# A change to a kernel

A Trainium2 kernel in raw Bass. Each change is traced through the code before it is run; then its result is given, and at the end why.

## The inputs

From the reference program:

~~~python
kernel_name = 'mk_hybrid_d1_jaxref_r8_64b8ea'
~~~

The reference program's inputs, by name, type and shape:

~~~text
L0_attn_a_embeddings: float32 [8, 512, 128]
L0_attn_a_W_Q: float32 [128, 128]
L0_attn_a_W_K: float32 [128, 128]
L0_attn_a_W_V: float32 [128, 128]
L0_attn_b_ln1_w: float32 [128]
L0_attn_b_ln1_b: float32 [128]
L0_attn_b_ln2_w: float32 [128]
L0_attn_b_ln2_b: float32 [128]
L0_attn_b_att_tmk: float32 [1, 1, 128]
L0_attn_b_att_tmv: float32 [1, 1, 128]
L0_attn_b_att_tmr: float32 [1, 1, 128]
L0_attn_b_time_decay: float32 [128]
L0_attn_b_time_first: float32 [128]
L0_attn_b_Wk: float32 [128, 128]
L0_attn_b_Wv: float32 [128, 128]
L0_attn_b_Wr: float32 [128, 128]
L0_attn_b_Wo: float32 [128, 128]
L0_attn_b_ffn_tmk: float32 [1, 1, 128]
L0_attn_b_ffn_tmr: float32 [1, 1, 128]
L0_attn_b_Wkey: float32 [512, 128]
L0_attn_b_Wrec: float32 [128, 128]
L0_attn_b_Wval: float32 [128, 512]
L0_ffn_Wg: float32 [128, 32]
L0_ffn_W1: float32 [32, 128, 64]
L0_ffn_W2: float32 [32, 64, 128]
L0_ffn_W3: float32 [32, 128, 64]
L0_ffn_Ws1: float32 [128, 128]
L0_ffn_Ws2: float32 [128, 128]
L0_ffn_Ws3: float32 [128, 128]
~~~

## The kernel

This version passes the check below. Parts that the changes do not touch are left out, as marked.

~~~python
from contextlib import ExitStack
from typing import NamedTuple
import concourse.bass as bass
from concourse import mybir
ALU = mybir.AluOpType
ACT = mybir.ActivationFunctionType
AX_X = mybir.AxisListType.X
F32 = mybir.dt.float32
F32R = mybir.dt.float32r
BF16 = mybir.dt.bfloat16
P = 128
B = 8
S = 512
D = 128
T = S // P
E = 32
H = 64
TOP_K = 4
CAPACITY = 4 * (B * S * TOP_K) // E
PAIRS = E * H // P
# ... lines 21 to 93 left out
EPS = 1e-5
SCALE = 1.0 / float(D) ** 0.5
MASKED = -1.0e30
NEVER = -1.0e38
# ... lines 98 to 115 left out
def hybrid_kernel(nc, x_in, att_mats, mats, key_in, vecs, w_gate, w1_in, w3_in, w2_in, x_out):
    with ExitStack() as ctx:
        def sb(name, shape, dt=F32):
            return ctx.enter_context(nc.sbuf_tensor(name, shape, dt))
# ... lines 120 to 125 left out
        x_sb = sb("x_sb", [P, B, T, D])
        am = sb("am", [P, 3, D])
        mt = sb("mt", [P, N_MATS, D])
        vec = sb("vec", [P, 11])
        wg = sb("wg", [P, E])
# ... lines 131 to 139 left out
        qk_m = sb("qk_m", [P, D])
        ident = sb("ident", [P, P])
        ident_b = sb("ident_b", [P, P], BF16)
        causal_b = sb("causal_b", [P, P], BF16)
        tri_b = sb("tri_b", [P, P], BF16)
        ones_b = sb("ones_b", [P, P], BF16)
# ... lines 146 to 169 stand in the diff
        r_sum = sb("r_sum", [P, T])
        r_ri = sb("r_ri", [P, T])
        r_p = sb("r_p", [P, T, E])
        r_top = sb("r_top", [P, T, 8])
        r_rep = sb("r_rep", [P, T, E + TOP_K])
        r_sel = sb("r_sel", [P, T, E], BF16)
        r_ws = sb("r_ws", [P, T, E])
        r_w = sb("r_w", [P, T * E])
        r_carry = sb("r_carry", [P, E])
        r_wT = sb("r_wT", [P, S])
# ... lines 180 to 190 left out
        t_u = sb("t_u", [P, T, D])
# ... lines 192 to 198 left out
        t_pp = sb("t_pp", [P, 1 + S])
        t_aa = sb("t_aa", [P, 1 + S])
        t_bb = sb("t_bb", [P, 1 + S])
# ... lines 202 to 205 left out
        t_u2 = sb("t_u2", [P, T, D])
# ... lines 207 to 210 left out
        t_hn = t_ri[:, :].rearrange("p (t d) -> p t d", t=T)
        w2_stage = f_kk[:, :, :].rearrange("p a (b c) -> p (a b) c", c=P)
        f_hn, f_h, f_d, f_xk, f_xr = a_xn, a_xT, a_g, a_p, a_pT
        f_g = a_p[:, :]
        f_tr = wide(a_v[:, :, :])
# ... lines 216 to 223 stand in the diff
        pq = bank("pq")
        pu, pv = bank("pu"), bank("pv")
        u_scratch = nc.dram_tensor("u_scratch", [KEPT, P, S], F32, kind="Internal").ap()
        w_scratch = nc.dram_tensor("w_scratch", [2 * B, GROUPS, GP, 2, S], F32, kind="Internal").ap()
# ... lines 228 to 234 stand in the diff
            "m_hl_dve m_hl_pool m_y m_ys m_yT m_x in_w2f u_out u_in "
            "t_stats t_mvs t_ve t_rstd t_nm t_hn t_tr t_h t_d t_xk t_kps t_vps t_rps t_k t_v t_r t_pp t_a0 t_a1 t_qq t_b0 t_b1 "
            "t_expa t_expb t_ev t_n2 t_aa t_bb t_n1 t_d1 t_den t_num t_ri t_y t_rw t_ops t_u t_u2 "
            "f_stats f_mvs f_ve f_rstd f_nm f_hn f_tr f_h f_d f_xk f_xh f_xl f_key f_rk f_kk f_rec f_zero f_tr2 f_kv f_g f_x "
            "out_done stats_seen"
        ).split()
        sig = {n: sem("s_" + n) for n in names}
# ... lines 242 to 297 left out
        def split_low(eng, g, p, signal):
            at = halves_at(g, p)
            eng.wait_ge(sig["m_hh"], split_units.index(UNITS * g + p) + 1)
            eng.tensor_tensor(m_hl[:, at, :], hidden(g, p), m_hh[:, at, :].bitcast(F32), ALU.subtract)\
               .then_inc(sig[signal], 1)
        def chunk(c):
            return x_sb[:, c, :, :]
        def att_places(n, i):
            if n > 0:
                return pv, a_p, pu, a_pT, pu
            return ((pv, a_p, pb[0], a_pT, pu), (pa[0], m_th[:, 0, :], pb[1], m_v[:, 0, :], pv),
                    (pa[1], m_th[:, 1, :], py, m_v[:, 1, :], pb[0]))[i]
# ... lines 310 to 317 left out
        def out_bank(it):
            return pq if it.begin is None and it.cmix is None else pv
# ... lines 320 to 329 left out
        def router_bank(cmix):
            return pq if cmix is None else pv
        @block.sync
        def _(sp):
            sp.dma_start(chunk(0), xv[0]).then_inc(sig["in_x0"], 16)
            sp.dma_start(w_stage[:, 0:PAIRS, :], w1_in).then_inc(sig["in_w1"], 16)
            sp.dma_start(w_stage[:, PAIRS:2 * PAIRS, :], w3_in).then_inc(sig["in_w3"], 16)
            sp.dma_start(chunk(1), xv[1]).then_inc(sig["in_x1"], 16)
# ... lines 338 to 343 left out
            for c in range(2, B):
                sp.dma_start(chunk(c), xv[c]).then_inc(sig["in_xr"], 16)
            def keep(it):
# ... lines 347 to 351 left out
                if it.out is not None and it.out < KEPT:
                    sp.wait_ge(sig["t_u2"], it.out + 1)
                    sp.dma_start(u_scratch[it.out], wide(t_u[:, :, :])).then_inc(sig["u_out"], 16)
            def spread_weights(q):
                sp.wait_ge(sig["r_wT"], q + 1)
                rows = w_scratch[q].rearrange("j a h s -> (j a h) s")
                if q == 0:
                    sp.dma_start(rows, r_wT[0:E, :]).then_inc(sig["w_out"], 16)
                else:
                    sp.dma_start(rows.rearrange("e (t s) -> (e t) s", t=T), r_wT[:, 0:P]).then_inc(sig["w_out"], 16)
# ... lines 362 to 376 left out
            def store(c):
                sp.wait_ge(sig["m_x"], B + c + 1)
                sp.dma_start(ov[c], chunk(c)).then_inc(sig["out_done"], 16)
# ... lines 380 to 386 left out
            for h in range(2):
                tiles = slice(T // 2 * h, T // 2 * (h + 1))
                sp.wait_ge(sig["m_x"], 2 * B + h)
                sp.dma_start(ov[B - 1][:, tiles, :], x_sb[:, B - 1, tiles, :]).then_inc(sig["out_done"], 16)
            sp.wait_ge(sig["out_done"], 16 * (B + 1))
        @block.gpsimd
        def _(pool):
# ... lines 394 to 398 left out
            pool.memset(minus_half[:, :], -0.5).then_inc(sig["c_pool"], 1)
# ... lines 400 to 409 left out
                               pattern=[[P, GP], [1, P]], channel_multiplier=-H).then_inc(sig["c_pool"], 1)
            pool.wait_ge(sig["c_pool"], 12)
            pool.affine_select(out=spread[:, :, :], in_=spread[:, :, :], compare_op=ALU.is_ge, fill=0.0, base=H - 1,
# ... lines 413 to 419 stand in the diff
                if g == 0 and p < SPREAD:
                    return
                if g == 0 and p == SPREAD:
# ... lines 423 to 427 left out
                pool.tensor_tensor(hidden(g, p), gated(g, p), m_wb[:, p % (GRING * GP), :],
                                   ALU.mult).then_inc(sig["m_h"], 1)
            def att_step(n, slot):
                if slot == (4, 9, 3, 0, 9, 15, 14, 14)[n]:
                    rsqrt(a_rs[:, :], a_ve[:, :], "a_vedone", n + 1, "a_rstd")
# ... lines 433 to 438 stand in the diff
                    pool.tensor_tensor(m_xl[:, q % 2, :], r_xT[:, :], m_xh[:, q % 2, :].bitcast(F32),
                                       ALU.subtract).then_inc(sig["m_xl"], 1)
            def weights_step(slot):
# ... lines 442 to 466 left out
            def low_quarter(i, low, src, high, made):
                part = quarter(i)
                pool.wait_ge(sig["c_w"], made)
                pool.tensor_tensor(low[:, part, :], src[:, part, :], high[:, part, :].bitcast(F32),
# ... lines 471 to 477 stand in the diff
                if slot == (27, 26, 28, 19, 32, 31, 25, 28)[m]:
                    pool.wait_ge(sig["t_pp"], m + 1)
                    pool.tensor_tensor(t_ea[:, 1, :], t_k[:, :], t_pp[:, 1:1 + S], ALU.subtract).then_inc(sig["t_a1"], 1)
                if slot == (28, 26, 26, 24, 31, 32, 31, 27)[m]:
                    pool.wait_ge(sig["t_qq"], m + 1)
                    pool.tensor_tensor(t_eb[:, 0, :], t_pp[:, 0:S], maxima(m), ALU.subtract).then_inc(sig["t_b0"], 1)
                if slot == (32, 30, 34, 33, 51, 40, 44, 37)[m]:
                    pool.wait_ge(sig["t_expa"], m + 1)
                    pool.tensor_tensor(t_ev[:, :], t_ea[:, 1, :], t_v[:, :], ALU.mult).then_inc(sig["t_ev"], 1)
                if slot == (33, 44, 33, 34, 44, 52, 46, 29)[m]:
                    pool.wait_ge(sig["t_expb"], m + 1)
                    pool.tensor_tensor(t_n2[:, :], t_eb[:, 1, :], t_v[:, :], ALU.mult).then_inc(sig["t_n2"], 1)
            def channel_step(m, slot):
                if slot == (40, 43, 42, 38, 37, 45, 51, 35)[m]:
                    kept(pool, m)
                    pool.tensor_tensor(wide(chunk(m)), wide(chunk(m)), wide(t_u2[:, :, :]), ALU.add)\
                        .then_inc(sig["f_x"], 1)
                if slot == (16, 20, 17, 18, 17, 25, 7, 16)[m]:
                    rsqrt(a_rs[:, :], a_ve[:, :], "f_ve", m + 1, "f_rstd")
# ... lines 497 to 526 left out
        @block.scalar
        def _(act):
            act.dma_start(am[:, :, :], att_mats).then_inc(sig["in_am"], 16)
            act.dma_start(vec[:, :], vecs).then_inc(sig["in_vec"], 16)
# ... lines 531 to 537 stand in the diff
                if not (isinstance(k, int) and k < 2):
                    act.wait_ge(sig["m_v"], k if p == 0 else k - 1)
                if not by_tanh(g, p):
                    ins = act.activation(m_th[:, p % 2, :], pa[p % 2][:, :], ACT.Silu)
                else:
                    ins = act.activation(m_th[:, p % 2, :], pa[p % 2][:, :], ACT.Tanh, scale=0.5)
                ins.then_inc(sig["m_th"], 1)
            def att_step(n, slot):
                if slot == (0, 9, 15, 14, 26, 21, 25, 27)[n]:
                    if n > 0:
                        act.wait_ge(sig["a_sh"], n)
                        act.wait_ge(sig["a_tr"], n)
                        normalise(a_xn, chunk(n), a_rs, a_sh, "a_xn")
                if slot == (0, 9, 17, 17, 28, 28, 29, 29)[n]:
                    act.wait_ge(sig["a_tr"], n + 1)
                    if n == 1:
                        act.wait_ge(sig["a_s"], 3)
                    act.activation(a_xT[:, 0:S], pu[:, :], ACT.Copy).then_inc(sig["a_xT"], 1)
                if slot == (0, 11, 23, 26, 30, 33, 31, 35)[n]:
                    act.wait_ge(sig["a_gps"], n + 1)
                    act.activation(a_g[:, :], pv[:, :], ACT.Copy).then_inc(sig["a_g"], 1)
                if slot == (3, 16, 32, 29, 35, 36, 36, 36)[n]:
                    act.wait_ge(sig["a_vps"], n + 1)
                    act.activation(wide(a_v[:, :, :]), pu[:, :], ACT.Copy).then_inc(sig["a_v"], 1)
# ... lines 562 to 573 left out
            def att_exp(n, i, tiles, at):
                act.wait_ge(sig["a_nm"], 3 * n + i + 1)
                scored, prob = att_places(n, i)[:2]
                if n > 0:
# ... lines 578 to 584 stand in the diff
                turned, dst = att_places(n, i)[2:4]
                act.activation(dst[:, 0:P * blocks], turned[:, 0:P * blocks], ACT.Copy).then_inc(sig["a_pTs"], 1)
            def pro_step(q, slot, cmix):
                if slot == (8, 23, 20, 15, 19, 19, 19, 22, 15, 22, 17, 16, 20, 21, 22, 13)[q]:
                    vectors_loaded()
                    if q > 0:
                        act.wait_ge(sig["r_nm"], q)
                        normalise(r_xn, chunk(sequence(q)), r_rs, r_nm, "r_xn")
                if slot == (13, 26, 25, 22, 24, 23, 21, 24, 22, 24, 19, 25, 22, 29, 31, 16)[q]:
                    act.wait_ge(sig["r_tr"], q + 1)
                    wait(act, "t_n2", begun(q - 1))
                    act.activation(r_xT[:, :], router_bank(cmix)[:, :], ACT.Copy).then_inc(sig["r_xT"], 1)
                if slot == (16, 26, 27, 22, 24, 24, 23, 25, 23, 25, 21, 25, 23, 29, 31, 18)[q]:
                    act.activation(m_xh[:, q % 2, :], router_bank(cmix)[:, :], ACT.Copy).then_inc(sig["m_xh"], 1)
                if slot == (20, 30, 30, 26, 30, 32, 24, 30, 26, 30, 25, 27, 25, 33, 33, 19)[q]:
                    act.wait_ge(sig["r_lg"], q + 1)
                    act.activation(r_ex[:, :, 0:E], r_lg[:, :, :], ACT.Exp).then_inc(sig["r_ex"], 1)
                if slot == (31, 44, 43, 42, 43, 42, 42, 48, 42, 45, 45, 45, 41, 48, 43, 33)[q]:
                    act.wait_ge(sig["r_wTps"], q + 1)
                    wait(act, "w_out", 16 * q)
                    if q == 0:
                        act.activation(r_wT[0:E, :], pq[0:E, :], ACT.Copy).then_inc(sig["r_wT"], 1)
                    else:
                        act.activation(r_wT[:, 0:P], pq[:, 0:P], ACT.Copy).then_inc(sig["r_wT"], 1)
            def time_begin(m, slot, q):
# ... lines 610 to 621 stand in the diff
                                   scale=vec[:, LN1_W:LN1_W + 1]).then_inc(sig["t_h"], 1)
                if slot == (26, 26, 28, 26, 28, 30, 26, 31)[m]:
                    act.wait_ge(sig["t_kps"], m + 1)
                    act.wait_ge(sig["r_tr"], q + 1)
                    act.activation(t_k[:, :], pq[:, :], ACT.Copy).then_inc(sig["t_k"], 1)
                if slot == (28, 32, 33, 30, 34, 41, 33, 34)[m]:
# ... lines 628 to 630 left out
                    act.activation(t_v[:, :], pq[:, :], ACT.Copy).then_inc(sig["t_v"], 1)
                if slot == (39, 35, 39, 37, 44, 44, 41, 36)[m]:
                    act.wait_ge(sig["t_rps"], m + 1)
                    act.activation(t_r[:, :], pq[:, :], ACT.Tanh, scale=0.5).then_inc(sig["t_r"], 1)
# ... lines 635 to 642 left out
            def channel_step(m, slot):
                if slot == (27, 37, 27, 35, 29, 36, 33, 34)[m]:
                    act.wait_ge(sig["f_xk"], 2 * m + 1)
                    act.activation(f_xh[:, :], f_xk[:, :], ACT.Copy).then_inc(sig["f_xh"], 1)
                if slot == (22, 28, 22, 28, 22, 32, 17, 25)[m]:
                    act.wait_ge(sig["f_nm"], m + 1)
                    normalise(f_hn, t_u2, a_rs, f_nm, "f_hn")
                if slot == (23, 35, 23, 32, 22, 34, 19, 32)[m]:
                    act.wait_ge(sig["f_tr"], m + 1)
                    act.activation(f_h[:, 1:1 + S], pu[:, :], ACT.Identity, bias=vec[:, LN2_B:LN2_B + 1],
                                   scale=vec[:, LN2_W:LN2_W + 1]).then_inc(sig["f_h"], 1)
                if slot == (31, 40, 34, 37, 33, 39, 38, 39)[m]:
                    relu_square(m, 0, pv)
                if slot == (36, 41, 35, 42, 33, 39, 34, 42)[m]:
                    act.wait_ge(sig["f_rec"], m + 1)
                    act.activation(f_tr, pu[:, :], ACT.Tanh, scale=0.5).then_inc(sig["f_tr2"], 1)
                if slot == (35, 41, 38, 43, 35, 43, 40, 42)[m]:
                    relu_square(m, 1, pv)
                if slot == (45, 42, 45, 43, 43, 45, 44, 42)[m]:
                    relu_square(m, 2, pu)
                if slot == (45, 43, 45, 47, 43, 46, 45, 43)[m]:
                    relu_square(m, 3, pv)
# ... lines 665 to 671 left out
            def normalise(dst, src, rs, nm, signal):
                for t in range(T):
                    ins = act.activation(dst[:, t, :], src[:, t, :], ACT.Identity, bias=nm[:, t:t + 1],
                                         scale=rs[:, t:t + 1])
                ins.then_inc(sig[signal], 1)
            def split_high(g, p):
# ... lines 678 to 687 left out
                act.activation(m_hh[:, halves_at(g, p), :], hidden(g, p), ACT.Copy).then_inc(sig["m_hh"], 1)
            def out_copy(g):
# ... lines 690 to 692 left out
                act.activation(m_y[:, :], py[:, :], ACT.Copy).then_inc(sig["m_ys"], 1)
# ... lines 694 to 726 left out
            for h in range(2):
                half = slice(S // 2 * h, S // 2 * (h + 1))
                act.activation(m_y[:, half], py[:, half], ACT.Copy).then_inc(sig["m_ys"], 1)
        @block.tensor
        def _(pe):
            def keep_clock(n):
                for _ in range(n):
                    pe.matmul(pq[:, :].rearrange("p (t d) -> p t d", t=T), ones_b[:, :],
                              ones_b[:, :].unsqueeze(1).broadcast_to([P, T, P]), start=True, stop=True)
# ... lines 736 to 739 left out
            pe.matmul(pv[:, 0:D], am[:, 0, :], am[:, 1, :], start=True, stop=True).then_inc(sig["c_qkm_ps"], 1)
            keep_clock(FILL[1])
            def turn(ps, src, signal, by_tile=None):
# ... lines 743 to 746 left out
                ins.then_inc(sig[signal], 1)
# ... lines 748 to 812 left out
            def out_turn(g, ps, q=None):
# ... lines 814 to 816 left out
                if q is not None:
                    pe.wait_ge(sig["r_wT"], q)
# ... lines 819 to 821 left out
            def att_step(n, slot, n_chunk, n_chunk_in_pv):
                if slot == (0, 8, 19, 19, 28, 29, 28, 30)[n]:
                    if n == 1:
                        keep_clock(FILL[2])
                    if n > 0:
                        pe.wait_ge(sig["a_xn"], T + n)
                    if n == 1:
                        pe.wait_ge(sig["a_add"], 3)
                    turn(pu, a_xn, "a_tr", "a_xn" if n == 0 else None)
                if slot == (0, 8, 23, 22, 32, 34, 30, 33)[n]:
                    if n < 2:
                        keep_clock(FILL[3 + n])
                    pe.wait_ge(sig["c_qkm"], 1)
                    pe.wait_ge(sig["a_xT"], n + 1)
                    if n_chunk is not None and n_chunk_in_pv:
                        pe.wait_ge(sig["m_x"], n_chunk)
                    pe.matmul(pv[:, :], qk_m[:, :], a_xT[:, 0:S], start=True, stop=True).then_inc(sig["a_gps"], 1)
                if slot == (1, 11, 26, 22, 33, 34, 30, 33)[n]:
# ... lines 840 to 842 left out
                    ins.then_inc(sig["a_vps"], 1)
                if slot == (0, 14, 30, 28, 33, 35, 36, 36)[n]:
                    pe.wait_ge(sig["a_g"], n + 1)
# ... lines 846 to 850 left out
                if slot == (6, 24, 42, 38, 41, 40, 40, 40)[n]:
                    pe.wait_ge(sig["a_v"], n + 1)
# ... lines 853 to 863 left out
            def scores(n, i, tiles, at):
                scored = att_places(n, i)[0]
                if n > 0 and i > 0:
                    pe.wait_ge(sig["a_exp"], 3 * n + i)
# ... lines 868 to 872 left out
                ins.then_inc(sig["a_s"], 1)
            def probs(n, i, blocks):
                if n == 0:
                    keep_clock(FILL[5 + i])
                pe.wait_ge(sig["a_exp"], 3 * n + i + 1)
                prob, turned = att_places(n, i)[1:3]
                if n > 0:
                    pe.wait_ge(sig["a_add"], 3 * n + i)
                for j in range(blocks):
                    ins = pe.transpose(turned[:, P * j:P * (j + 1)], prob[:, P * j:P * (j + 1)], ident[:, :])
                ins.then_inc(sig["a_pT"], 1)
            def values(n, i, tiles, at):
                if n == 0:
                    keep_clock(FILL[8 + i])
                pe.wait_ge(sig["a_pTs"], 3 * n + i + 1)
# ... lines 888 to 892 left out
                ins.then_inc(sig["a_o"], 1)
            def pro_step(q, slot, begin, cmix):
                ps = router_bank(cmix)
                if slot == (12, 28, 26, 24, 24, 23, 22, 28, 21, 28, 21, 24, 23, 26, 30, 18)[q]:
# ... lines 897 to 906 left out
                    else:
                        wait(pe, "r_wT", q)
                    turn(ps, r_xn, "r_tr", "r_xn" if q == 0 else None)
                if slot == (14, 30, 30, 26, 26, 27, 24, 30, 24, 30, 24, 29, 26, 28, 33, 21)[q]:
                    if q == 0:
                        pe.wait_ge(sig["in_wg"], 16)
                    if q == 0:
                        pe.wait_ge(sig["r_xT"], 1)
                        pe.wait_ge(sig["a_add"], 3)
# ... lines 916 to 921 left out
                if slot == (25, 43, 42, 41, 37, 40, 38, 46, 38, 47, 34, 44, 39, 40, 44, 30)[q]:
                    pe.wait_ge(sig["r_sel"], q + 1)
# ... lines 924 to 942 left out
            def spread_step(slot):
                if slot == (35,)[0]:
                    pe.wait_ge(sig["r_wT"], 1)
                    for p in range(SPREAD):
                        pe.matmul((pq, py)[p % 2][:, :], spread[:, p, :], r_wT[:, :], start=True, stop=True)\
                          .then_inc(sig["c_wb"], 1)
            def time_begin(m, slot, q, cmix):
                if slot == (16, 17, 19, 16, 19, 18, 17, 13)[m]:
                    pe.wait_ge(sig["t_hn"], m + 1)
                    pe.wait_ge(sig["r_wT"], q)
                    wait(pe, "t_u2", m)
                    turn(pq, t_hn, "t_tr")
# ... lines 955 to 975 left out
            def time_out(m, slot, q):
                if slot == (9, 7, 7, 9, 8, 13, 5, 6)[m]:
                    pe.wait_ge(sig["t_rw"], m + 1)
                    pe.wait_ge(sig["r_wT"], q)
# ... lines 980 to 983 left out
            def channel_step(m, slot, q):
# ... lines 985 to 987 left out
                if slot == (33, 42, 34, 41, 33, 42, 39, 39)[m]:
# ... lines 989 to 991 left out
                    key(m, 0, pv)
# ... lines 993 to 998 left out
                if slot == (34, 42, 36, 42, 34, 42, 41, 42)[m]:
                    pe.wait_ge(sig["f_rk"], FB * m + 1)
                    key(m, 1, pv)
# ... lines 1002 to 1004 left out
                if slot == (44, 45, 43, 44, 39, 45, 44, 44)[m]:
                    pe.wait_ge(sig["f_rk"], FB * m + 2)
                    key(m, 3, pv)
# ... lines 1008 to 1062 left out
                pe.wait_ge(sig["m_ys"], 2 * B + h)
                for t in range(T // 2 * h, T // 2 * (h + 1)):
                    ins = pe.transpose(ps[:, P * t:P * (t + 1)], m_y[:, P * t:P * (t + 1)], ident[:, :])
                ins.then_inc(sig["m_yT"], 1)
# ... lines 1067 to 1077 stand in the diff
                ins.then_inc(sig[s_st], 1)
                dve.wait_ge(sig[s_st], n + 1)
                dve.sem_inc(sig["stats_seen"], 1)
                for t in range(T):
# ... lines 1082 to 1090 stand in the diff
                                      ALU.subtract, ALU.mult).then_inc(sig[signal], 1)
            def open_gate(g, p):
                k = UNITS * g + p
                r = p % 2
                if by_tanh(g, p):
                    dve.wait_ge(sig["m_th"], k + 1)
                    dve.scalar_tensor_tensor(out=m_th[:, r, :], in0=m_th[:, r, :], scalar=1.0, in1=pa[r][:, :],
                                             op0=ALU.add, op1=ALU.mult).then_inc(sig["m_u"], 1)
# ... lines 1099 to 1101 left out
            def gate(g, p):
# ... lines 1103 to 1110 left out
                if not by_tanh(g, p):
                    dve.tensor_tensor(gated(g, p), m_th[:, r, :], pb[r][:, :], ALU.mult).then_inc(sig["m_v"], 1)
                    return
                dve.wait_ge(sig["m_u"], tanh_units.index(k) + 1)
                dve.scalar_tensor_tensor(out=gated(g, p), in0=m_th[:, r, :], scalar=0.5, in1=pb[r][:, :],
                                         op0=ALU.mult, op1=ALU.mult).then_inc(sig["m_v"], 1)
            def add_out(g, ps):
# ... lines 1118 to 1120 left out
                dve.wait_ge(sig["m_yT"], g)
                dve.tensor_tensor(wide(chunk(c)), wide(chunk(c)), ps[:, :], ALU.add).then_inc(sig["m_x"], 1)
            def att_step(n, slot):
                if slot == (0, 1, 6, 0, 10, 18, 13, 14)[n]:
# ... lines 1125 to 1137 stand in the diff
                    row_max(n, 1, (2,), (0,))
                if slot == (8, 27, 40, 37, 40, 40, 40, 40)[n]:
                    add_att(n, 0, (0, 1))
                if slot == (6, 33, 41, 41, 42, 42, 42, 43)[n]:
# ... lines 1142 to 1166 left out
            def low_part(low, src, high, made):
                dve.wait_ge(sig["c_w"], made)
                dve.tensor_tensor(low, src, high.bitcast(F32), ALU.subtract).then_inc(sig["c_w"], 1)
# ... lines 1170 to 1180 stand in the diff
                dve.reciprocal(a_ri[:, a:b], a_sum[:, a:b]).then_inc(sig["a_ri"], 1)
                dve.wait_ge(sig["a_ri"], 3 * n + i + 1)
                dve.wait_ge(sig["a_o"], 3 * n + i + 1)
                for t in tiles:
                    ins = dve.scalar_tensor_tensor(out=chunk(n)[:, t, :], in0=att_places(n, i)[4][:, P * t:P * (t + 1)],
                                                   scalar=a_ri[:, t:t + 1], in1=chunk(n)[:, t, :],
                                                   op0=ALU.mult, op1=ALU.add)
                ins.then_inc(sig["a_add"], 1)
            def pro_step(q, slot, cmix):
                if slot == (16,)[0] and q == 0:
                    dve.wait_ge(sig["a_add"], 2)
                    for t in range(T - 1):
                        dve.bn_stats(r_st[:, t, :], chunk(0)[:, t, :])
                if slot == (17, 13, 0, 2, 7, 8, 7, 10, 7, 0, 4, 11, 8, 1, 4, 7)[q]:
                    if layer_of(q) == 0:
                        dve.wait_ge(sig["a_add"], 3 * q + 3)
# ... lines 1197 to 1209 stand in the diff
                    dve.tensor_reduce(r_mx[:, :], lg, AX_X, ALU.max).then_inc(sig["r_mx"], 1)
                    dve.wait_ge(sig["r_mx"], q + 1)
                    dve.tensor_tensor(r_lg[:, :, :], lg, r_mx[:, :].unsqueeze(2).broadcast_to([P, T, E]),
                                      ALU.subtract).then_inc(sig["r_lg"], 1)
                if slot == (24, 32, 31, 34, 35, 31, 25, 39, 28, 37, 39, 31, 26, 35, 37, 22)[q]:
                    dve.wait_ge(sig["r_ex"], q + 1)
# ... lines 1216 to 1225 stand in the diff
                    for t in range(T):
                        ins = dve.max(r_top[:, t, :], r_ex[:, t, :])
                    ins.then_inc(sig["r_top"], 1)
                    dve.wait_ge(sig["r_top"], q + 1)
                    dve.memset(r_top[:, :, TOP_K:8], -1.0).then_inc(sig["r_pad"], 1)
                    constants_set()
                    dve.wait_ge(sig["r_pad"], q + 1)
                    for t in range(T):
                        ins = dve.match_replace(r_rep[:, t, :], r_top[:, t, :], r_ex[:, t, :], -2.0)
# ... lines 1235 to 1245 stand in the diff
                    position = pq[:, 0:T * E].rearrange("p (t e) -> p t e", t=T)
                    dve.tensor_tensor(position, position, r_carry[:, :].unsqueeze(1).broadcast_to([P, T, E]),
                                      ALU.add).then_inc(sig["r_pos"], 1)
                    dve.wait_ge(sig["r_pos"], q + 1)
                    dve.wait_ge(sig["r_ws"], q + 1)
                    dve.scalar_tensor_tensor(out=routed(q), in0=position, scalar=float(CAPACITY),
                                             in1=r_ws[:, :, :], op0=ALU.is_le, op1=ALU.mult).then_inc(sig["r_w"], 1)
                    if isinstance(q, int) and q == B - 1:
                        dve.memset(r_carry[:, :], 0.0).then_inc(sig["r_carry"], 1)
                    else:
                        dve.tensor_tensor(r_carry[:, :], pq[:, T * E:(T + 1) * E], r_carry[:, :],
                                          ALU.add).then_inc(sig["r_carry"], 1)
            def time_begin(m, slot):
# ... lines 1259 to 1271 stand in the diff
                    mix(m, t_xv, MIX_V)
                if slot == (22, 23, 23, 20, 24, 22, 17, 24)[m]:
                    mix(m, t_xr, MIX_R)
                if slot == (25, 27, 25, 26, 31, 31, 29, 30)[m]:
                    dve.wait_ge(sig["t_k"], m + 1)
                    dve.tensor_tensor_scan(out=t_pp[:, 1:1 + S], data0=decay[:, 0:1].to_broadcast([P, S]),
                                           data1=t_k[:, :], initial=NEVER, op0=ALU.add, op1=ALU.max)\
                       .then_inc(sig["t_pp"], 1)
                    dve.wait_ge(sig["t_pp"], m + 1)
                if slot == (26, 28, 26, 29, 35, 35, 35, 32)[m]:
                    dve.scalar_tensor_tensor(out=maxima(m), in0=t_k[:, :], scalar=vec[:, FIRST:FIRST + 1],
                                             in1=t_pp[:, 0:S], op0=ALU.add, op1=ALU.max).then_inc(sig["t_qq"], 1)
                if slot == (26, 28, 26, 30, 35, 34, 36, 32)[m]:
                    dve.scalar_tensor_tensor(out=t_ea[:, 0, :], in0=t_pp[:, 0:S], scalar=decay[:, 0:1],
                                             in1=t_pp[:, 1:1 + S], op0=ALU.add, op1=ALU.subtract).then_inc(sig["t_a0"], 1)
                if slot == (29, 29, 28, 31, 35, 36, 36, 32)[m]:
                    dve.wait_ge(sig["t_qq"], m + 1)
                    dve.scalar_tensor_tensor(out=t_eb[:, 1, :], in0=t_k[:, :], scalar=vec[:, FIRST:FIRST + 1],
                                             in1=maxima(m), op0=ALU.add, op1=ALU.subtract).then_inc(sig["t_b1"], 1)
            def mix(m, dst, c):
                if m in MIXED:
                    dve.wait_ge(sig["t_d"], m + 1)
                    dve.scalar_tensor_tensor(out=dst[:, :], in0=t_d[:, :], scalar=vec[:, c:c + 1], in1=t_h[:, 0:S],
                                             op0=ALU.mult, op1=ALU.add).then_inc(sig["t_xk"], 1)
            def fold_step(slot):
                if slot == (5,)[0]:
                    dve.wait_ge(sig["in_vec"], 16)
                    dve.wait_ge(sig["c_qkm_ps"], 1)
                    for k, (mat, c) in enumerate(((M_K, MIX_K), (M_V, MIX_V), (M_R, MIX_R))):
                        dve.tensor_scalar(folded_mats[k], mt[:, mat, :], vec[:, c:c + 1], None, ALU.mult)\
                           .then_inc(sig["c_fold"], 1)
            def time_finish(m, slot):
                if slot == (41, 41, 40, 40, 0, 1, 1, 47)[m]:
                    dve.wait_ge(sig["t_ev"], m + 1)
                    dve.tensor_tensor_scan(out=t_aa[:, 1:1 + S], data0=t_ea[:, 0, :], data1=t_ev[:, :], initial=0.0,
                                           op0=ALU.mult, op1=ALU.add).then_inc(sig["t_aa"], 1)
                if slot == (41, 41, 41, 40, 2, 3, 3, 39)[m]:
                    dve.tensor_tensor_scan(out=t_bb[:, 1:1 + S], data0=t_ea[:, 0, :], data1=t_ea[:, 1, :], initial=0.0,
                                           op0=ALU.mult, op1=ALU.add).then_inc(sig["t_bb"], 1)
                if slot == (43, 41, 41, 44, 2, 20, 21, 48)[m]:
                    dve.wait_ge(sig["t_expb"], m + 1)
                    dve.wait_ge(sig["t_aa"], m + 1)
                    dve.wait_ge(sig["t_rps"], m + 1)
                    dve.tensor_tensor(t_n1[:, :], t_eb[:, 0, :], t_aa[:, 0:S], ALU.mult).then_inc(sig["t_n1"], 1)
                if slot == (42, 41, 41, 40, 2, 12, 27, 43)[m]:
                    dve.wait_ge(sig["t_bb"], m + 1)
                    dve.tensor_tensor(t_d1[:, :], t_eb[:, 0, :], t_bb[:, 0:S], ALU.mult).then_inc(sig["t_d1"], 1)
                if slot == (42, 43, 42, 42, 37, 15, 40, 44)[m]:
                    dve.wait_ge(sig["t_d1"], m + 1)
                    dve.tensor_tensor(t_d1[:, :], t_d1[:, :], t_eb[:, 1, :], ALU.add).then_inc(sig["t_den"], 1)
                if slot == (47, 46, 50, 47, 40, 46, 42, 50)[m]:
                    dve.wait_ge(sig["t_n2"], m + 1)
                    dve.wait_ge(sig["t_n1"], m + 1)
                    dve.tensor_tensor(t_n1[:, :], t_n1[:, :], t_n2[:, :], ALU.add).then_inc(sig["t_num"], 1)
# ... lines 1326 to 1334 left out
                if slot == (53, 50, 50, 51, 46, 49, 49, 50)[m]:
                    dve.wait_ge(sig["t_ri"], T * m + T)
                    dve.wait_ge(sig["t_num"], m + 1)
                    dve.tensor_tensor(t_ri[:, :], t_n1[:, :], t_ri[:, :], ALU.mult).then_inc(sig["t_y"], 1)
                if slot == (53, 50, 51, 53, 46, 49, 51, 50)[m]:
                    dve.wait_ge(sig["t_y"], m + 1)
                    dve.wait_ge(sig["t_r"], m + 1)
                    dve.scalar_tensor_tensor(out=t_n1[:, :], in0=t_r[:, :], scalar=1.0, in1=t_ri[:, :],
                                             op0=ALU.add, op1=ALU.mult).then_inc(sig["t_rw"], 1)
            def time_out(m, slot):
                if slot == (12, 8, 9, 6, 12, 14, 4, 5)[m]:
                    dve.wait_ge(sig["t_ops"], m + 1)
                    dve.wait_ge(sig["t_u"], m + 1)
                    dve.scalar_tensor_tensor(out=wide((t_u if m < KEPT else t_u2)[:, :, :]), in0=pq[:, :], scalar=0.5,
                                             in1=wide(t_u[:, :, :]), op0=ALU.mult, op1=ALU.add).then_inc(sig["t_u2"], 1)
            def channel_step(m, slot):
# ... lines 1351 to 1353 left out
                if slot == (5, 13, 0, 13, 0, 13, 1, 6)[m] and m == 0:
                    dve.wait_ge(sig["a_add"], 3 * B)
                    dve.memset(f_h[:, 0:1], 0.0).then_inc(sig["f_zero"], 1)
# ... lines 1357 to 1366 stand in the diff
                    blend(m, f_xr, FMIX_R)
                if slot == (50, 47, 49, 52, 51, 49, 51, 46)[m]:
                    dve.wait_ge(sig["f_tr2"], m + 1)
                    dve.wait_ge(sig["f_kv"], m + 1)
                    dve.scalar_tensor_tensor(out=f_g, in0=f_tr, scalar=1.0, in1=pu[:, :],
                                             op0=ALU.add, op1=ALU.mult).then_inc(sig["f_g"], 1)
                if slot == (50, 48, 52, 53, 53, 51, 52, 52)[m]:
                    dve.wait_ge(sig["f_g"], m + 1)
                    dve.wait_ge(sig["f_x"], 2 * m + 1)
                    dve.scalar_tensor_tensor(out=wide(chunk(m)), in0=f_g, scalar=0.5, in1=wide(chunk(m)),
                                             op0=ALU.mult, op1=ALU.add).then_inc(sig["f_x"], 1)
            def blend(m, dst, c):
                dve.wait_ge(sig["f_d"], m + 1)
                dve.scalar_tensor_tensor(out=dst[:, :], in0=f_d[:, :], scalar=vec[:, c:c + 1], in1=f_h[:, 0:S],
                                         op0=ALU.mult, op1=ALU.add).then_inc(sig["f_xk"], 1)
# ... lines 1382 to 1395 left out
            def weigh(p):
                dve.wait_ge(sig["m_v"], p + 1)
                dve.wait_ge(sig["c_wb"], p + 1)
                dve.tensor_tensor(hidden(0, p), gated(0, p), (pq, py)[p][:, :], ALU.mult).then_inc(sig["m_h"], 1)
# ... lines 1400 to 1432 left out
            dve.tensor_scalar(decay[:, :], decay[:, :], -1.0, None, ALU.mult).then_inc(sig["c_dec"], 1)
# ... lines 1434 to 1441 left out
            for h, ps in enumerate((pq, pu)):
                half = slice(S // 2 * h, S // 2 * (h + 1))
                dve.wait_ge(sig["m_yT"], 2 * B + h)
                dve.tensor_tensor(wide(chunk(B - 1))[:, half], wide(chunk(B - 1))[:, half], ps[:, half],
                                  ALU.add).then_inc(sig["m_x"], 1)
def kernel(**inputs):
# ... lines 1448 to 1456 left out
    arrays = {
# ... lines 1458 to 1468 left out
        "w1": np.ascontiguousarray(get("ffn_W1").transpose(1, 0, 2).reshape(D, PAIRS, P)),
        "w3": np.ascontiguousarray(get("ffn_W3").transpose(1, 0, 2).reshape(D, PAIRS, P)),
        "w2": np.ascontiguousarray(get("ffn_W2").reshape(PAIRS, P, D).transpose(1, 0, 2)),
    }
    nc = _bacc.Bacc("TRN2", target_bir_lowering=False, num_devices=1)
    args = [nc.dram_tensor("in_" + n, a.shape, mybir.dt.from_np(a.dtype), kind="ExternalInput").ap() for n, a in arrays.items()]
    args.append(nc.dram_tensor("x_out", (B, S, D), F32, kind="ExternalOutput").ap())
# ... lines 1476 to 1478 left out
~~~

## The check

Each version is built for the chip and then run in the instruction-level simulator with its race detector on. The run must end, and the outputs must be finite and agree with the reference within bounds. A version can fail by a data race, a semaphore race, a deadlock, NaN or inf, wrong values, a read of memory that it has not written, or a refusal by the build. The simulator fills memory that was never written with NaN and refuses most reads of bytes that still belong to an earlier tile. The race detector takes semaphore waits and drains, with what follows from them, as order. Queue order serves between TensorE's matmuls and transposes, except in the row-tile case below; on another engine it does not order a compute instruction's write after an earlier compute instruction's read, whatever the distance. It also counts as data races, when nothing orders them, two engines on one PSUM bank and 32-partition quadrant, reads included; two matmuls from different row tiles of one tiling mode into one bank and quadrant; and two Pool instructions in which different Q7 cores both read or both write the same 16 partitions, the cores being counted from each operand's start partition. A wait on an engine's compute instruction covers its earlier compute instructions. Most reads of SBUF or PSUM bytes last written under another tensor's name are refused, padding included.

## Change 1, to the kernel above

~~~diff
--- before.py
+++ after.py
@@ -146,24 +146,23 @@
         minus_half = sb("minus_half", [P, 2 * T])
         decay = sb("decay", [P, 1])
         a_st = sb("a_st", [P, T, 6])
-        a_mv = sb("a_mv", [P, T, 2])
+        a_q = sb("a_q", [P, T, 4])
+        a_mv, a_rs = a_q[:, :, 1:3], a_q[:, :, 0]
         a_ve = sb("a_ve", [P, T])
-        a_rs = sb("a_rs", [P, T])
         a_xn = sb("a_xn", [P, T, D])
         a_xT = sb("a_xT", [P, 1 + S])
         a_g = sb("a_g", [P, S])
         a_v = sb("a_v", [P, T, D])
         a_p = sb("a_p", [P, S])
         a_pT = sb("a_pT", [P, S])
-        a_mx = sb("a_mx", [P, T])
         a_nm = sb("a_nm", [P, T])
         a_sh = sb("a_sh", [P, T])
         a_sum = sb("a_sum", [P, T])
         a_ri = sb("a_ri", [P, T])
         r_st = sb("r_st", [P, T, 6])
-        r_mv = sb("r_mv", [P, T, 2])
+        r_q = sb("r_q", [P, T, 4])
+        r_mv, r_rs = r_q[:, :, 1:3], r_q[:, :, 0]
         r_ve = sb("r_ve", [P, T])
-        r_rs = sb("r_rs", [P, T])
         r_mx = sb("r_mx", [P, T])
         r_lg = sb("r_lg", [P, T, E])
         r_ex = sb("r_ex", [P, T, E + TOP_K])
@@ -216,8 +215,9 @@
         r_xn, r_xT = t_k[:, :].rearrange("p (t d) -> p t d", t=T), t_v
         key_stage = t_xk[:, :]
         r_nm, t_nm, f_nm = sb("r_nm", [P, T]), sb("t_nm", [P, 2 * T]), a_nm
-        t_st, t_mv = sb("t_st", [P, T, 6]), sb("t_mv", [P, T, 2])
-        t_ve, t_rs = sb("t_ve", [P, 2 * T]), sb("t_rs", [P, 2 * T])
+        t_st, t_q = sb("t_st", [P, T, 6]), sb("t_q", [P, T, 5])
+        t_mv, t_rs, t_rs2 = t_q[:, :, 2:4], t_q[:, :, 1], t_q[:, :, 0]
+        t_ve = sb("t_ve", [P, T, 2])
         pa = [bank("pa0"), bank("pa1")]
         pb = [bank("pb0"), bank("pb1")]
         py = bank("py")
@@ -228,7 +228,7 @@
         names = (
             "in_x0 in_x1 in_xr in_am in_vec in_wg in_w1 in_w3 in_w2 in_mt in_key "
             "c_pool c_dve c_dec0 c_dec c_qkm_ps c_qkm c_fold "
-            "a_stats a_mvs a_vedone a_rstd a_sh a_xn a_tr a_xT a_gps a_vps a_g a_v a_s a_mx a_nm a_exp a_pT a_pTs a_o a_ri a_add "
+            "a_stats a_mvs a_vedone a_rstd a_sh a_xn a_tr a_xT a_gps a_vps a_g a_v a_s a_nm a_exp a_pT a_pTs a_o a_ri a_add "
             "r_stats r_mvs r_vedone r_rstd r_nm r_xn r_tr r_xT m_xh m_xl r_lgps r_mx r_lg r_ex r_sum r_ri r_p r_top r_pad r_rep "
             "r_sel r_ws r_cnt r_pos r_w r_carry r_wTps r_wT w_out "
             "c_w c_wl c_wb m_a m_b m_th m_u m_v m_h m_hh "
@@ -413,7 +413,10 @@
                                pattern=[[-P, GP], [-1, P]], channel_multiplier=H).then_inc(sig["c_pool"], 1)
             def rsqrt(out, in_, ready, n, signal):
                 pool.wait_ge(sig[ready], n)
-                pool.tensor_tensor(out, in_, minus_half[:, 0:out.shape[1]], ALU.pow).then_inc(sig[signal], 1)
+                half = minus_half[:, 0:T]
+                if len(out.shape) == 3:
+                    half = minus_half[:, :].rearrange("p (t k) -> p t k", t=T)
+                pool.tensor_tensor(out, in_, half, ALU.pow).then_inc(sig[signal], 1)
             def unit(g, p):
                 if p == PAIRS:
                     return
@@ -433,6 +436,14 @@
             def pro_step(q, slot):
                 if slot == (34, 13, 16, 2, 6, 10, 7, 9, 6, 3, 11, 10, 7, 1, 2, 4)[q]:
                     rsqrt(r_rs[:, :], r_ve[:, :], "r_vedone", q + 1, "r_rstd")
+                if slot == (28, 41, 37, 38, 37, 36, 30, 43, 36, 40, 40, 38, 36, 42, 40, 29)[q]:
+                    pool.wait_ge(sig["r_ri"], q + 1)
+                    pool.tensor_tensor(r_p[:, :, :], r_ex[:, :, 0:E], r_ri[:, :].unsqueeze(2).broadcast_to([P, T, E]),
+                                       ALU.mult).then_inc(sig["r_p"], 1)
+                if slot == (28, 41, 37, 38, 37, 36, 30, 43, 36, 40, 40, 38, 36, 42, 40, 29)[q]:
+                    pool.wait_ge(sig["r_p"], q + 1)
+                    pool.wait_ge(sig["r_sel"], q + 1)
+                    pool.tensor_tensor(r_ws[:, :, :], r_sel[:, :, :], r_p[:, :, :], ALU.mult).then_inc(sig["r_ws"], 1)
                 if slot == (35, 24, 22, 18, 19, 20, 18, 29, 37, 26, 40, 22, 39, 21, 45, 33)[q]:
                     pool.wait_ge(sig["r_xT"], q + 1)
                     pool.wait_ge(sig["m_xh"], q + 1)
@@ -471,7 +482,7 @@
                                    ALU.subtract).then_inc(sig["c_wl"], 1)
             def time_begin(m, slot):
                 if slot == (1, 0, 0, 1, 2, 1, 1, 1)[m]:
-                    rsqrt(t_rs[:, :], t_ve[:, :], "t_ve", 2 * m + 2, "t_rstd")
+                    rsqrt(t_q[:, :, 0:2], t_ve[:, :, :], "t_ve", 2 * m + 2, "t_rstd")
                 if slot == (13, 17, 19, 12, 17, 18, 15, 15)[m]:
                     pool.wait_ge(sig["t_h"], m + 1)
                     pool.tensor_tensor(t_d[:, :], t_h[:, 1:1 + S], t_h[:, 0:S], ALU.subtract).then_inc(sig["t_d"], 1)
@@ -531,7 +542,7 @@
             act.wait_ge(sig["in_vec"], 16)
             act.activation(decay[:, :], vec[:, DECAY:DECAY + 1], ACT.Exp).then_inc(sig["c_dec0"], 1)
             act.wait_ge(sig["c_qkm_ps"], 1)
-            act.activation(qk_m[:, :], pv[:, 0:D], ACT.Copy).then_inc(sig["c_qkm"], 1)
+            act.activation(qk_m[:, :], pv[:, 0:D], ACT.Identity, scale=SCALE).then_inc(sig["c_qkm"], 1)
             def unit(g, p):
                 k = UNITS * g + p
                 act.wait_ge(sig["m_a"], k + 1)
@@ -578,7 +589,7 @@
                     act.wait_ge(sig["a_pT"], 3 * n + i)
                 for t, o in zip(tiles, at):
                     ins = act.activation(prob[:, o:o + P * (t + 1)], scored[:, o:o + P * (t + 1)], ACT.Exp,
-                                         bias=a_nm[:, t:t + 1], scale=SCALE, accum_out=a_sum[:, t:t + 1])
+                                         bias=a_nm[:, t:t + 1], accum_out=a_sum[:, t:t + 1])
                 ins.then_inc(sig["a_exp"], 1)
             def turn_probs(n, i, blocks):
                 act.wait_ge(sig["a_pT"], 3 * n + i + 1)
@@ -610,12 +621,12 @@
                 if slot == (10, 12, 15, 13, 10, 13, 14, 8)[m]:
                     vectors_loaded()
                     act.wait_ge(sig["t_nm"], 2 * m + 2)
-                    normalise(t_hn, chunk(m), t_rs[:, T:2 * T], t_nm[:, T:2 * T], "t_hn")
+                    normalise(t_hn, chunk(m), t_rs2, t_nm[:, T:2 * T], "t_hn")
                 if slot == (20, 29, 21, 39, 20, 19, 21, 12)[m]:
                     vectors_loaded()
                     wait(act, "t_u2", m)
                     wait(act, "u_out", 16 * min(m, KEPT))
-                    normalise(t_u, chunk(m), t_rs[:, 0:T], t_nm[:, 0:T], "t_u")
+                    normalise(t_u, chunk(m), t_rs, t_nm[:, 0:T], "t_u")
                 if slot == (16, 17, 19, 16, 18, 19, 16, 15)[m]:
                     act.wait_ge(sig["t_tr"], m + 1)
                     act.activation(t_h[:, 1:1 + S], pq[:, :], ACT.Identity, bias=vec[:, LN1_B:LN1_B + 1],
@@ -1067,11 +1078,12 @@
         @block.vector
         def _(dve):
             for ap, value in ((r_ex[:, :, E:E + TOP_K], -1.0), (r_carry[:, :], 0.0), (t_h[:, 0:1], 0.0),
-                              (t_pp[:, 0:1], NEVER), (t_aa[:, 0:1], 0.0), (t_bb[:, 0:1], 0.0), (r_wT[:, :], 0.0)):
+                              (t_pp[:, 0:1], NEVER), (t_aa[:, 0:1], 0.0), (t_bb[:, 0:1], 0.0), (r_wT[:, :], 0.0),
+                              (a_q[:, :, 3], EPS), (r_q[:, :, 3], EPS), (t_q[:, :, 4], EPS)):
                 dve.memset(ap, value).then_inc(sig["c_dve"], 1)
-            dve.wait_ge(sig["c_dve"], 7)
+            dve.wait_ge(sig["c_dve"], 10)
             def constants_set():
-                dve.wait_ge(sig["c_dve"], 7)
+                dve.wait_ge(sig["c_dve"], 10)
             def row_stats(src, st, mv, n, s_st, s_mv, first=0):
                 for t in range(first, T):
                     ins = dve.bn_stats(st[:, t, :], src[:, t, :])
@@ -1082,9 +1094,10 @@
                     ins = dve.bn_aggr(mv[:, t, :], st[:, t, :])
                 ins.then_inc(sig[s_mv], 1)
                 dve.wait_ge(sig[s_mv], n + 1)
-            def shifts(dst, mv, rs, signal):
-                dve.scalar_tensor_tensor(out=dst, in0=mv[:, :, 0], scalar=-1.0, in1=rs, op0=ALU.mult,
-                                         op1=ALU.mult).then_inc(sig[signal], 1)
+            def widened(dst, var_eps, signal):
+                dve.tensor_reduce(dst, var_eps, AX_X, ALU.add).then_inc(sig[signal], 1)
+            def shifts(dst, rstd_mean, signal):
+                dve.tensor_reduce(dst, rstd_mean, AX_X, ALU.mult, negate=True).then_inc(sig[signal], 1)
             def normalise(dst, src, mv, rs, signal):
                 for t in range(T):
                     dve.tensor_scalar(dst[:, t, :], src[:, t, :], mv[:, t, 0:1], rs[:, t:t + 1],
@@ -1125,13 +1138,13 @@
                     if n < 2:
                         dve.wait_ge(sig["in_x1" if n else "in_x0"], 16)
                     row_stats(chunk(n), a_st, a_mv, n, "a_stats", "a_mvs")
-                    dve.tensor_scalar(a_ve[:, 0:T], a_mv[:, :, 1], EPS, None, ALU.add).then_inc(sig["a_vedone"], 1)
+                    widened(a_ve[:, :], a_q[:, :, 2:4], "a_vedone")
                 if slot == (0, 10, 11, 9, 19, 19, 22, 25)[n]:
                     dve.wait_ge(sig["a_rstd"], n + 1)
                     if n == 0:
                         normalise(a_xn, chunk(n), a_mv, a_rs, "a_xn")
                     else:
-                        shifts(a_sh[:, :], a_mv, a_rs[:, :], "a_sh")
+                        shifts(a_sh[:, :], a_q[:, :, 0:2], "a_sh")
                 if slot == (4, 18, 30, 28, 35, 33, 35, 35)[n]:
                     row_max(n, 0, (0, 1), (0, P))
                 if slot == (6, 21, 36, 36, 40, 39, 40, 40)[n]:
@@ -1170,11 +1183,9 @@
             def row_max(n, i, tiles, at):
                 dve.wait_ge(sig["a_s"], 3 * n + i + 1)
                 for t, o in zip(tiles, at):
-                    ins = dve.tensor_reduce(a_mx[:, t:t + 1], att_places(n, i)[0][:, o:o + P * (t + 1)], AX_X, ALU.max)
-                ins.then_inc(sig["a_mx"], 1)
-                dve.wait_ge(sig["a_mx"], 3 * n + i + 1)
-                a, b = tiles[0], tiles[-1] + 1
-                dve.tensor_scalar(a_nm[:, a:b], a_mx[:, a:b], -SCALE, None, ALU.mult).then_inc(sig["a_nm"], 1)
+                    ins = dve.tensor_reduce(a_nm[:, t:t + 1], att_places(n, i)[0][:, o:o + P * (t + 1)], AX_X, ALU.max,
+                                            negate=True)
+                ins.then_inc(sig["a_nm"], 1)
             def add_att(n, i, tiles):
                 a, b = tiles[0], tiles[-1] + 1
                 dve.wait_ge(sig["a_exp"], 3 * n + i + 1)
@@ -1197,13 +1208,13 @@
                     else:
                         dve.wait_ge(sig["f_x"], 2 * (q - B) + 2)
                     row_stats(chunk(sequence(q)), r_st, r_mv, q, "r_stats", "r_mvs", T - 1 if q == 0 else 0)
-                    dve.tensor_scalar(r_ve[:, :], r_mv[:, :, 1], EPS, None, ALU.add).then_inc(sig["r_vedone"], 1)
+                    widened(r_ve[:, :], r_q[:, :, 2:4], "r_vedone")
                 if slot == (17, 20, 18, 8, 18, 18, 10, 14, 13, 11, 13, 15, 13, 11, 12, 8)[q]:
                     dve.wait_ge(sig["r_rstd"], q + 1)
                     if q == 0:
                         normalise(r_xn, chunk(0), r_mv, r_rs, "r_xn")
                     else:
-                        shifts(r_nm[:, :], r_mv, r_rs[:, :], "r_nm")
+                        shifts(r_nm[:, :], r_q[:, :, 0:2], "r_nm")
                 if slot == (18, 28, 30, 24, 26, 23, 22, 27, 23, 29, 21, 26, 25, 26, 31, 19)[q]:
                     dve.wait_ge(sig["r_lgps"], q + 1)
                     lg = logit_bank(q, cmix)[:, 0:T * E].rearrange("p (t e) -> p t e", t=T)
@@ -1216,10 +1227,6 @@
                     dve.tensor_reduce(r_sum[:, :], r_ex[:, :, 0:E], AX_X, ALU.add).then_inc(sig["r_sum"], 1)
                     dve.wait_ge(sig["r_sum"], q + 1)
                     dve.reciprocal(r_ri[:, :], r_sum[:, :]).then_inc(sig["r_ri"], 1)
-                    dve.wait_ge(sig["r_ri"], q + 1)
-                    dve.scalar_tensor_tensor(out=r_p[:, :, :], in0=r_ex[:, :, 0:E], scalar=1.0,
-                                             in1=r_ri[:, :].unsqueeze(2).broadcast_to([P, T, E]),
-                                             op0=ALU.mult, op1=ALU.mult).then_inc(sig["r_p"], 1)
                 if slot == (20, 38, 37, 31, 28, 34, 26, 38, 34, 38, 26, 38, 31, 34, 37, 21)[q]:
                     constants_set()
                     dve.wait_ge(sig["r_ex"], q + 1)
@@ -1235,11 +1242,6 @@
                     ins.then_inc(sig["r_rep"], 1)
                     dve.wait_ge(sig["r_rep"], q + 1)
                     dve.tensor_scalar(r_sel[:, :, :], r_rep[:, :, 0:E], 0.0, None, ALU.is_lt).then_inc(sig["r_sel"], 1)
-                if slot == (28, 41, 37, 38, 37, 36, 30, 43, 36, 40, 40, 38, 36, 42, 40, 29)[q]:
-                    dve.wait_ge(sig["r_p"], q + 1)
-                    dve.wait_ge(sig["r_rep"], q + 1)
-                    dve.scalar_tensor_tensor(out=r_ws[:, :, :], in0=r_rep[:, :, 0:E], scalar=0.0, in1=r_p[:, :, :],
-                                             op0=ALU.is_lt, op1=ALU.mult).then_inc(sig["r_ws"], 1)
                 if slot == (28, 41, 39, 40, 40, 40, 38, 43, 38, 43, 40, 41, 37, 43, 42, 30)[q]:
                     dve.wait_ge(sig["r_cnt"], q + 1)
                     wait(dve, "r_carry", q)
@@ -1259,13 +1261,13 @@
                 if slot == (0, 2, 2, 1, 1, 2, 3, 2)[m]:
                     dve.wait_ge(sig["m_x"], m + 1)
                     row_stats(chunk(m), t_st, t_mv, m, "t_stats", "t_mvs")
-                    dve.tensor_scalar(t_ve[:, 0:T], t_mv[:, :, 1], EPS, None, ALU.add).then_inc(sig["t_ve"], 1)
-                    dve.tensor_scalar(t_ve[:, T:2 * T], t_mv[:, :, 1], 1.0 + EPS, EPS * EPS, ALU.mult,
+                    widened(t_ve[:, :, 1], t_q[:, :, 3:5], "t_ve")
+                    dve.tensor_scalar(t_ve[:, :, 0], t_mv[:, :, 1], 1.0 + EPS, EPS * EPS, ALU.mult,
                                       ALU.add).then_inc(sig["t_ve"], 1)
                 if slot == (4, 8, 11, 8, 8, 9, 12, 6)[m]:
                     dve.wait_ge(sig["t_rstd"], m + 1)
-                    shifts(t_nm[:, T:2 * T], t_mv, t_rs[:, T:2 * T], "t_nm")
-                    shifts(t_nm[:, 0:T], t_mv, t_rs[:, 0:T], "t_nm")
+                    shifts(t_nm[:, T:2 * T], t_q[:, :, 0:3:2], "t_nm")
+                    shifts(t_nm[:, 0:T], t_q[:, :, 1:3], "t_nm")
                 if slot == (19, 22, 20, 22, 24, 24, 20, 24)[m]:
                     mix(m, t_xk, MIX_K)
                 if slot == (20, 23, 22, 16, 22, 23, 22, 24)[m]:
@@ -1357,10 +1359,10 @@
                 if slot == (16, 22, 16, 19, 16, 20, 9, 17)[m]:
                     kept(dve, m)
                     row_stats(t_u2, a_st, a_mv, m, "f_stats", "f_mvs")
-                    dve.tensor_scalar(a_ve[:, 0:T], a_mv[:, :, 1], EPS, None, ALU.add).then_inc(sig["f_ve"], 1)
+                    widened(a_ve[:, :], a_q[:, :, 2:4], "f_ve")
                 if slot == (19, 26, 20, 23, 19, 28, 14, 22)[m]:
                     dve.wait_ge(sig["f_rstd"], m + 1)
-                    shifts(f_nm[:, :], a_mv, a_rs[:, 0:T], "f_nm")
+                    shifts(f_nm[:, :], a_q[:, :, 0:2], "f_nm")
                 if slot == (26, 35, 27, 34, 23, 34, 19, 32)[m]:
                     blend(m, f_xk, FMIX_K)
                 if slot == (26, 36, 27, 35, 29, 34, 25, 34)[m]:
~~~

### Trace

1. Hunks in order.
- Tiles: `a_mv`/`a_rs`, `r_mv`/`r_rs` become views of `a_q`, `r_q` [P,4,4]; `a_mx` goes. `t_q` [P,4,5] holds `t_rs2` (column 0), `t_rs` (1), `t_mv` (2:4); `t_ve` becomes [P,4,2].
- Names: `a_mx` is dropped.
- `rsqrt`: accepts a three-dimensional `out`.
- Pool `pro_step`: gains the `r_p` and `r_ws` products.
- Pool `time_begin`: one rsqrt over `t_q[:, :, 0:2]`.
- ACT: `qk_m` is copied with `scale=SCALE`; the Exp loses its scale; `normalise` takes `t_rs2` and `t_rs`.
- DVE: three EPS memsets, `c_dve` 7 to 10; `widened` and `shifts` become `tensor_reduce`; `row_max` writes `a_nm` directly; the `r_p` and `r_ws` blocks go.

2. Column layout. In `a_q`, 0 is rstd, 1 mean, 2 variance, 3 EPS. `bn_aggr(mv[:, t, :], ...)` fills columns 1 and 2. `widened(a_ve[:, :], a_q[:, :, 2:4], ...)` gives variance+EPS. `shifts(a_sh[:, :], a_q[:, :, 0:2], ...)` gives -(rstd*mean), the old value. `r_q` is identical. In `t_q`, 2:4 is mean and variance, 4 is EPS; `t_q[:, :, 3:5]` sums variance and EPS into `t_ve[:, :, 1]`, while `t_ve[:, :, 0]` gets the double-norm expression. Pool's pow maps index 0 to `t_rs2` and index 1 to `t_rs`. `t_q[:, :, 0:3:2]` selects columns 0 and 2, rs2 and mean; `1:3` selects rs and mean. They land in `t_nm[:, T:2 * T]` and `t_nm[:, 0:T]`, matching the two ACT calls. Values agree.

3. Shapes. `minus_half` is [P,8]; rearranged with t=4 it is [P,4,2], like `t_q[:, :, 0:2]`. Two-dimensional callers use [P,4]. Scalars such as `rs[:, t:t+1]` are [P,1] with a stride inside the partition; dim 0 still steps one row, which the Trainium skill's SBUF page demands. All reductions are F32 to F32, so no low-precision output. The last axis is free, which VectorE can reduce.

4. Is EPS written before its read? The memsets take `c_dve` to 10 and `dve.wait_ge(sig["c_dve"], 10)` follows directly. No later write names column 3 of `a_q`/`r_q` or column 4 of `t_q`. Any unseen foreign wait at 7 would still cover the first seven memsets, which are issued first. Closed.

5. Do packed columns create races? For n, DVE writes columns 1:3, waits `a_mvs`, reduces and increments `a_vedone`; Pool waits n+1 and writes column 0; DVE waits `a_rstd` n+1 and reads 0:2. The next `bn_aggr` rewrites mean after `shifts` read it, a write after a read on DVE, where queue order does not count. `dve.wait_ge(sig[s_st], n + 1)` stands between and covers earlier DVE instructions, `shifts` included. ACT reads only column 0, bytes DVE never writes. Pool's rewrite of column 0 keeps its earlier producer waits. For `t_ve`, m=0 waits 2 and m=7 waits 16; DVE waits `t_rstd` m+1 before rewriting either column. Closed.

6. `row_max` without `a_mx`. Each reduce writes a distinct column of `a_nm`; i=0 writes 0 and 1, i=1 writes 2, and the remaining call takes its own tile. The last one increments `a_nm`, whose total per call stays one. ACT waits `3 * n + i + 1`, covering the earlier reduce of the same call, so ACT does not read the score bank while DVE does. Does the lost self-wait expose a write after the previous n's Exp read? `add_att` waits `a_exp` for that n and i first. `f_nm` shares the bytes: `f_zero` waits `a_add` 3*B = 24, after all attention Exps. For channel steps, the old shift and wait chain is unchanged. Closed.

7. Scale. `qk_m` multiplies every `a_xT` into `a_g`, so scores carry SCALE once. The Exp is exp(score - max) instead of exp(SCALE*score - SCALE*max). The mask at -1e30, scaled or not, gives zero after Exp. Only rounding differs. ACT Identity with an immediate scale from PSUM is legal.

8. `r_p` on Pool. It waits `r_ri` q+1; DVE reached that after `r_ex` q+1, so ACT's Exp is covered. Operands are SBUF, so Pool's lack of PSUM access does not matter. `r_ws` reads `r_p`, a Pool write; `pool.wait_ge(sig["r_p"], q + 1)` orders it. `r_sel` is BF16 with exact 0 and 1 from the same `is_lt` test, so the product equals the old one. Both operations start at partition 0, so each core keeps its partitions.

9. Reuse across q. Could ACT overwrite `r_ex` for q+1 while Pool still reads q? ACT waits `r_lg` q+2, which DVE issues after `dve.wait_ge(sig["r_ws"], q + 1)` for q; Pool's `r_ws` follows its `r_p` wait. The same chain covers DVE rewriting `r_ri` and `r_sel`. Pool rewriting `r_ws` waits `r_sel` of the new q, later on DVE than the old `routed(q)` read. Pool rewriting `r_p` after its own read in `r_ws` is covered through `r_ri`, which follows DVE's `r_ws` wait. For q=0 there is no predecessor; q=15 follows the same chain.

10. Removed DVE self-waits. `r_rep` q+1 is still waited before `r_sel`. The old `r_ri` wait covered the reciprocal's read of `r_sum`; before the next `r_sum` write DVE waits `r_pos` and `r_ws`, the former an own later instruction. Match_replace rewriting `r_rep` after `r_sel` read it is covered through `r_cnt`, whose PE chain waits `r_sel`. Closed.

11. Can the new Pool waits lock? DVE makes `r_ri` at slots 24,32,31,34,...,22 and `r_sel` at 20,38,37,31,...,21; Pool waits at 28,41,37,38,...,29, never an earlier slot. For q=2 `r_sel` and Pool's wait are both at 37; for q=12 `r_ri` and `r_sel` are at 26 and 31 against 36. DVE consumes `r_ws` at 28,41,39,40,...,30, never before Pool's slot. q=0, 1 and 7 have equal slots (28, 41, 43), so Pool must not, before that block, wait for something DVE issues after it. The printed Pool waits do not show such a need: the m=7 `t_n2` at 29 depends on DVE `t_b1` at 32, before the DVE consumer slot of the late q's other than q=15 (30). Is q=15 with m=7? The driver loops and Pool `unit`'s waits are left out, so this pairing cannot be settled; no cycle follows from the printed lines.

12. Forecast. No fault follows. The riskiest new access is Pool's read of `r_ex` and `r_sel` against their next writers; it closes by `dve.wait_ge(sig["r_ws"], q + 1)`. The residual risk is a slot cycle through left-out loops, then a build objection to a multiply reduce. A pass is forecast.

Verdict before the run: it passes the check (chance of passing: 79 in 100).

### Result

The version deadlocked.

~~~text
DeadlockException: Deadlock detected!
simulate(): machine quiescent with 37 timeline(s) still parked — deadlock:
  core 0 I-1735: parked on SemWait { wait: SyncWait { sync_type: semaphore, id: 144, ant_name: Some("s_r_tr"), wait_mode: sem_ge_imm, wait_value: Some(1), wait_reg: None }, receive_overhead_ns: 8 }
  core 0 I-4077: parked on SemWait { wait: SyncWait { sync_type: semaphore, id: 143, ant_name: Some("s_r_xn"), wait_mode: sem_ge_imm, wait_value: Some(1), wait_reg: None }, receive_overhead_ns: 29 }
[cut]
~~~

## Trying a fix

The message, which is cut, shows waits for `s_r_xn` and `s_r_tr` to reach 1, so routing q=0 never delivered its first normalised tile; likely PE's `turn` and ACT's `r_xT` copy are parked. DVE normalises for q=0 after `r_rstd` 1. Pool makes that in `rsqrt` at its slot 34, but the added `r_p` block stands at Pool slot 28 and waits `r_ri` 1. `r_ri` needs `r_ex`, `r_lg`, `r_lgps`, `r_xT`, `r_tr` and `r_xn`: a cycle. Step 11 compared Pool slot 28 with DVE slots only, never with Pool's own 34. The added tuples' first entry set it off. A repair must put both products after the rsqrt. Slot 35 already carries q=0's `m_xl`; placing them behind it also keeps `m_xl` from waiting on routing. Every other q has its rsqrt earlier.

~~~diff
--- before.py
+++ after.py
@@ -437,12 +437,4 @@
                 if slot == (34, 13, 16, 2, 6, 10, 7, 9, 6, 3, 11, 10, 7, 1, 2, 4)[q]:
                     rsqrt(r_rs[:, :], r_ve[:, :], "r_vedone", q + 1, "r_rstd")
-                if slot == (28, 41, 37, 38, 37, 36, 30, 43, 36, 40, 40, 38, 36, 42, 40, 29)[q]:
-                    pool.wait_ge(sig["r_ri"], q + 1)
-                    pool.tensor_tensor(r_p[:, :, :], r_ex[:, :, 0:E], r_ri[:, :].unsqueeze(2).broadcast_to([P, T, E]),
-                                       ALU.mult).then_inc(sig["r_p"], 1)
-                if slot == (28, 41, 37, 38, 37, 36, 30, 43, 36, 40, 40, 38, 36, 42, 40, 29)[q]:
-                    pool.wait_ge(sig["r_p"], q + 1)
-                    pool.wait_ge(sig["r_sel"], q + 1)
-                    pool.tensor_tensor(r_ws[:, :, :], r_sel[:, :, :], r_p[:, :, :], ALU.mult).then_inc(sig["r_ws"], 1)
                 if slot == (35, 24, 22, 18, 19, 20, 18, 29, 37, 26, 40, 22, 39, 21, 45, 33)[q]:
                     pool.wait_ge(sig["r_xT"], q + 1)
@@ -450,4 +442,11 @@
                     pool.tensor_tensor(m_xl[:, q % 2, :], r_xT[:, :], m_xh[:, q % 2, :].bitcast(F32),
                                        ALU.subtract).then_inc(sig["m_xl"], 1)
+                if slot == (35, 41, 37, 38, 37, 36, 30, 43, 36, 40, 40, 38, 36, 42, 40, 29)[q]:
+                    pool.wait_ge(sig["r_ri"], q + 1)
+                    pool.tensor_tensor(r_p[:, :, :], r_ex[:, :, 0:E], r_ri[:, :].unsqueeze(2).broadcast_to([P, T, E]),
+                                       ALU.mult).then_inc(sig["r_p"], 1)
+                    pool.wait_ge(sig["r_p"], q + 1)
+                    pool.wait_ge(sig["r_sel"], q + 1)
+                    pool.tensor_tensor(r_ws[:, :, :], r_sel[:, :, :], r_p[:, :, :], ALU.mult).then_inc(sig["r_ws"], 1)
             def weights_step(slot):
                 w1, w3 = w_stage[:, 0:PAIRS, :], w_stage[:, PAIRS:2 * PAIRS, :]
~~~

Pool now issues q=0's rsqrt at 34, then `m_xl` and the two products at 35, so `r_rstd` 1 no longer waits on `r_ri` 1. DVE's consumer at its slot 28 follows both producers. For q=10 the shared slot 40 now runs `m_xl` first, whose inputs ACT makes before `r_ex`. Counts and space stay unchanged. The remaining risk is a second cycle through left-out unit or weight waits, or a race that the deadlock hid. Chance of passing: 85 in 100.

The patched version passed the check.

The run confirms that putting both products behind Pool's slot-34 rsqrt cures the deadlock; the patched version was not run on a chip. All of the change is kept, and no semaphore wait is added. Placing the products behind `m_xl` reorders q=0 and q=10, and no run tested that move alone. It frees `m_xl` of routing only there: for q=8 the products at 36 still precede `m_xl` at 37. Which engines hold the two parked waits was a guess.

## Why change 1 failed

The deciding rule is program order: an engine runs its own stream in order, so its slots rank only its own instructions. In the passing kernel DVE did both products, so Pool did not need `r_ri` before slot 34.

A chip would hang too: the Trainium skill's TensorE page calls the GPSIMD queue strict FIFO per Q7, so nothing lets slot 34 overtake.

The trace in hindsight. Step 11 went wrong. It asked whether Pool must, before the new block, "wait for something DVE issues after it", and answered "The printed Pool waits do not show such a need". It compared Pool's 28 with DVE's 24 and 20, as if slots were times shared by all engines. It never compared the block with its neighbour in the same function, whose tuple begins `(34, 13, 16, ...)`: 34 lies after 28 for q=0 alone.

The step then left the matter to loops not printed. The logits matmul's own lines are left out, but its wait for `r_xT` and DVE's for `r_rstd` are printed, and they are enough to make the cycle the first suspect. The step also listed q=0, 1 and 7 as the indices where Pool's new slot equals that of DVE's consumer of `r_ws`; q=10 is equal as well (40 and 40).

Step 5 followed `a_rstd` but not `r_rstd` for q=0. Step 9 checked the order of reuse, which was not the risk. Step 12's "No fault follows" rests on step 11 and is false with it. It did name a slot cycle as the residual risk, but placed it in left-out loops.

To carry over. When work with a semaphore wait moves to another in-order queue, compare its slot, for every loop index, with the slots on that same queue of each instruction that the wait depends on through the other engines. Equal or earlier slots on the producing engine prove nothing about that.
